# A change to a kernel

A Trainium2 kernel in Tile for eight cores. Each change is traced through the code before it is run; then its result is given, and at the end why.

## The inputs

From the reference program:

~~~python
kernel_name = 'mk_vit_tower_d1_tok_img1024_r4_0c5a11'
~~~

The reference program's inputs, by name, type and shape, before any split over the cores:

~~~text
x: bfloat16 [16, 3, 96, 96]
L0_tok_weight: bfloat16 [256, 768]
L0_tok_class_token: bfloat16 [1, 1, 256]
L0_tok_pos_embedding: bfloat16 [1, 1, 256]
L0_attn_Wqkv: bfloat16 [256, 768]
L0_attn_Wout: bfloat16 [256, 256]
L0_attn_bout: bfloat16 [256]
L0_ffn_w_q: bfloat16 [256, 512]
L0_ffn_w_k: bfloat16 [256, 512]
L0_ffn_w_gate: bfloat16 [256, 64]
L0_ffn_value_experts: bfloat16 [8, 8, 256, 64]
L0_ffn_output_experts: bfloat16 [8, 8, 64, 256]
~~~

## The kernel

This version passes the check below.

~~~python
import numpy as np
import ml_dtypes
from concourse import bass, mybir
BF = mybir.dt.bfloat16
F32 = mybir.dt.float32
ALU = mybir.AluOpType
ACT = mybir.ActivationFunctionType
AX = mybir.AxisListType
NEG = -1.0e30
MAGIC = 12582912.0
P = 37
T = 74
def input_shard_spec():
    return {"x": (("core_a", "core_b", "hbm"), None, None, None)}
def _consts():
    bf = ml_dtypes.bfloat16
    def pack(items):
        cols, parts, off = {}, [], 0
        for name, a in items:
            full = np.zeros((128, a.shape[1]), np.float32)
            full[: a.shape[0]] = a
            cols[name] = (off, a.shape[0], a.shape[1])
            off += a.shape[1]
            parts.append(full)
        return np.concatenate(parts, 1).astype(bf), cols
    perm = np.zeros((72, 72))
    for b in range(2):
        for c in range(3):
            for h in range(6):
                for s in range(2):
                    perm[b * 36 + c * 12 + h * 2 + s, (c * 2 + s) * 12 + b * 6 + h] = 1
    a_items = [("perm", perm), ("eye6", np.eye(6)), ("ident", np.eye(128))]
    i2 = np.zeros((P, 128))
    i2[:, :P] = np.eye(P)
    i2[:, 64 : 64 + P] = np.eye(P)
    k = np.arange(P)
    onesb = np.zeros((128, 128))
    onesb[:P, :P] = 1
    onesb[64 : 64 + P, 64 : 64 + P] = 1
    i2x = np.zeros((128, P))
    i2x[:P] = np.eye(P)
    i2x[64 : 64 + P] = np.eye(P)
    swp = np.zeros((128, 128))
    for r in range(128):
        swp[r ^ 1, r] = 1
    sel = np.zeros((2, 128, 128))
    for u in range(2):
        for q in range(128):
            sel[u, 2 * (q % 64) + u, q] = 1
    l2 = np.zeros((2, T))
    l2[0] = 1
    l2[1, 0] = 1
    l2[1, P] = 1
    b_items = [
        ("i2", i2),
        ("mkq", np.where(k[:, None] > k[None, :], NEG, 0.0)),
        ("mqk", np.where(k[None, :] > k[:, None], NEG, 0.0)),
        ("onesb", onesb),
        ("i2x", i2x),
        ("swp", swp),
        ("sel0", sel[0]),
        ("sel1", sel[1]),
        ("l2", l2),
        ("rev", np.tile(8.0 - np.arange(8), (128, 1))),
    ]
    ca, acols = pack(a_items)
    i = np.arange(8, dtype=np.float32)
    theta = np.power(np.float32(10000.0), np.float32(-2.0) * (i - np.float32(1.0)) / np.float32(16)).astype(np.float32)
    ang = np.arange(P, dtype=np.float32)[:, None] * theta[None, :]
    cos, sin = np.cos(ang), np.sin(ang)
    r = np.arange(128)
    pair = (r % 16) // 2
    sgn = np.where(r % 2 == 0, -1.0, 1.0)
    ct = np.tile(cos[:, pair].T, (1, 2))
    st = np.tile((sin[:, pair] * sgn[None, :]).T, (1, 2))
    cs = np.where((r % 32 < 16)[:, None], ct, st)
    cb, bcols = pack(b_items + [("ct", ct), ("st", st), ("cs", cs)])
    return ca, acols, cb, bcols
def kernel(tc, ins, outs):
    nc = tc.nc
    ca_np, acols, cb_np, bcols = _consts()
    ca_d = nc.inline_tensor(ca_np, name="ca_const")
    cb_d = nc.inline_tensor(cb_np, name="cb_const")
    x = ins["x"]
    with (
        tc.sbuf_pool(name="sb", bufs=1) as sb,
        tc.psum_pool(name="ps", bufs=1) as pp,
    ):
      with tc.manual_schedule():
        def ps(name, shape, bank, dt=F32):
            return pp.tile(shape, dt, name=name, offset=bank * 2048)
        def st(name, shape, dt=BF):
            return sb.tile(shape, dt, name=name)
        mm = nc.tensor.matmul
        V_ = nc.vector
        S_ = nc.scalar
        G_ = nc.gpsimd
        X = st("X", [72, 768])
        CA = st("CA", list(ca_np.shape))
        W = st("W", [128, 2, 768])
        Wqkv = st("Wqkv", [128, 2, 768])
        R2 = st("R2", [2, 256])
        CB = st("CB", list(cb_np.shape))
        Wo = st("Wo", [128, 4, 256])
        Bo = st("Bo", [1, 256])
        Wg = st("Wg", [128, 2, 64])
        Wq = st("Wq", [128, 2, 512])
        Wk = st("Wk", [128, 2, 512])
        V = st("V", [128, 4, 8, 4, 64])
        V2 = st("V2", [128, 4, 4, 4, 128])
        O = st("O", [128, 32, 256])
        S_.preload_act_table_set("natural_log_exp_and_others")
        dma = nc.sync.dma_start
        tw = ins["L0_tok_weight"].rearrange("(c p) n -> p c n", c=2)
        wor = ins["L0_attn_Wout"].rearrange("(c j r) n -> j r c n", j=4, r=16)
        vr = ins["L0_ffn_value_experts"].rearrange("e h (p c) k -> e p h (c k)", c=4)
        orr = ins["L0_ffn_output_experts"].rearrange("e (g h) k d -> g (h k) e d", h=2)
        Ov = O[:].rearrange("p (g e) d -> p g e d", g=4)
        pc = lambda n: ins[n].rearrange("(p c) n -> p c n", c=2)
        def load_v(e):
            dma(out=V[64 * (e % 2) : 64 * (e % 2) + 64, e // 2].rearrange("p h c k -> p h (c k)"), in_=vr[e])
        def load_wo(j):
            dma(out=Wo[32 * j : 32 * j + 16], in_=wor[j])
        dma(out=X[:], in_=x.rearrange("b c (h s p) w -> (b c h s) (p w)", s=2, p=8))
        S_.dma_start(out=CA[:], in_=ca_d[:, :])
        dma(out=W[:, 0], in_=tw[:, 0])
        S_.dma_start(out=W[:, 1], in_=tw[:, 1])
        wz = st("wz", [128, 512])
        V_.memset(wz[:, 0:256].bitcast(F32), 0.0)
        V_.memset(wz[:, 256:512].bitcast(F32), 0.0)
        onef = st("onef", [128, 128], F32)
        G_.memset(onef[:], 1.0)
        ones = st("ones", [128, 128])
        G_.memset(ones[:], 1.0)
        oneb = st("oneb", [128, 128])
        G_.memset(oneb[:], 1.0 / 256)
        eps6 = st("eps6", [128, 2], F32)
        G_.memset(eps6[:, 0:1], 1e-6)
        G_.memset(eps6[:, 1:2], 1e-5)
        xTs, sqs = [], []
        for i in range(2):
            xT = st(f"xT{i}", [128, 2, 2, 64])
            G_.memset(xT[:, :, :, 36:64].bitcast(F32), 0.0)
            xTs.append(xT)
            sqs.append(st(f"sq{i}", [128, 2, 2, 64]))
        v1 = st("v1", [128, 272])
        G_.memset(v1[:, 256:272], 0.0)
        G_.memset(Wo[:].bitcast(F32), 0.0)
        dma(out=Wqkv[:], in_=pc("L0_attn_Wqkv"))
        dma(out=CB[:], in_=cb_d[:, :])
        dma(out=R2[0:1, :], in_=ins["L0_tok_pos_embedding"][0])
        dma(out=R2[1:2, :], in_=ins["L0_tok_class_token"][0])
        dma(out=Wq[:], in_=pc("L0_ffn_w_q"))
        load_wo(0)
        load_wo(1)
        dma(out=Wk[:], in_=pc("L0_ffn_w_k"))
        load_wo(2)
        load_wo(3)
        load_v(0)
        dma(out=Bo[:], in_=ins["L0_attn_bout"].rearrange("(o n) -> o n", o=1))
        dma(out=Wg[:], in_=pc("L0_ffn_w_gate"))
        for e in range(1, 8):
            load_v(e)
        for g in range(4):
            dma(out=Ov[:, g], in_=orr[g])
        def ca(name, rows=None, hi=None):
            o, r, n = acols[name]
            return CA[0 : (rows or r), o : o + (hi or n)]
        def cb(name, rows=None):
            o, r, n = bcols[name]
            return CB[0 : (rows or r), o : o + n]
        ident = ca("ident")
        warm = ps("warm", [128, 512], 5)
        def fill(n, cols=512):
            for _ in range(n):
                mm(warm[:, 0:cols], lhsT=wz[:, 0:128], rhs=wz[:, 0:cols], start=True, stop=True)
        A = st("A", [72, 6])
        X2 = st("X2", [72, 6, 128])
        Xw = X[:].rearrange("r (p w q) -> r w p q", p=8, w=6)
        X2w = X2[:].rearrange("r w (p q) -> r w p q", p=8)
        V_.tensor_reduce(out=A[:], in_=Xw, axis=AX.XY, op=ALU.max, apply_absolute_value=True)
        S_.copy(out=X2w[:, 0:4], in_=Xw[:, 0:4])
        G_.tensor_copy(out=X2w[:, 4:6], in_=Xw[:, 4:6])
        idp = st("idp", [64, 64, 2])
        G_.tensor_copy(out=idp[:], in_=ca("ident", rows=64, hi=64).unsqueeze(2).broadcast_to([64, 64, 2]))
        psA = ps("psA", [6, 72], 3, BF)
        psX = ps("psX", [128, 6, 72], 2, BF)
        psU = ps("psU", [128, 1], 6)
        psW = [ps("psW0", [128, 3, 256], 0, BF), ps("psW1", [128, 3, 256], 1, BF)]
        psB = ps("psB", [128, 2, 6, 12], 4)
        WA = st("WA", [128, 2, 768])
        U16 = mybir.dt.uint16
        def wabs(c):
            V_.tensor_scalar(out=WA[:, c].bitcast(U16), in0=W[:, c].bitcast(U16), scalar1=0x7FFF, scalar2=None, op0=ALU.bitwise_and)
        def wsum(c):
            for g in range(6):
                mm(psU[:], lhsT=WA[:, c, g * 128 : g * 128 + 128], rhs=ones[:, 0:1], start=(c == 0 and g == 0), stop=(c == 1 and g == 5))
        def wtrans(c, gs):
            for g in gs:
                ch, s = g // 2, g % 2
                src = W[:, c, s * 384 : (s + 1) * 384].rearrange("o (n t) -> o t n", t=3)[:, ch]
                nc.tensor.transpose(out=psW[g // 3][:, g % 3, c * 128 : (c + 1) * 128], in_=src, identity=ident)
        fill(6)
        fill(1, 256)
        nc.tensor.transpose(out=psA[:], in_=A[:], identity=ca("perm"))
        for w in range(6):
            nc.tensor.transpose(out=psX[:, w], in_=X2[:, w], identity=ca("perm"))
        wabs(0)
        wtrans(0, range(6))
        M = st("M", [6, 12])
        V_.tensor_reduce(out=M[:], in_=psA[:].rearrange("w (g n) -> w n g", g=6), axis=AX.X, op=ALU.max)
        XS = st("XS", [128, 6, 72])
        S_.copy(out=XS[:], in_=psX[:])
        XTs = st("XTs", [128, 6, 72])
        Ms = st("Ms", [6, 2, 12], F32)
        V_.tensor_scalar(out=Ms[:, 1], in0=M[:], scalar1=1e-8, scalar2=1.0 / 127.0, op0=ALU.max, op1=ALU.mult)
        wabs(1)
        V_.reciprocal(out=Ms[:, 0], in_=Ms[:, 1])
        D = st("D", [6, 2, 6, 12], F32)
        def dexp(u, eng):
            eng.tensor_tensor(
                out=D[:, u], in0=Ms[:, u].unsqueeze(1).broadcast_to([6, 6, 12]),
                in1=ca("eye6").unsqueeze(2).broadcast_to([6, 6, 12]), op=ALU.mult,
            )
        def bcast(u):
            mm(psB[:, u].rearrange("p w n -> p (w n)"), lhsT=onef[0:6, :], rhs=D[:, u].rearrange("r w n -> r (w n)"), start=True, stop=True)
        dexp(0, V_)
        dexp(1, G_)
        V_.tensor_tensor(out=XTs[:], in0=XS[:], in1=XS[:], op=ALU.mult)
        wsum(0)
        wsum(1)
        bcast(0)
        asum = st("asum", [128, 1], F32)
        V_.tensor_copy(out=asum[:], in_=psU[:])
        MS = ps("MS", [128, 512], 2)
        psS, psM2 = MS[:, 128:129], MS[:, 0:72]
        wtrans(1, range(3))
        mm(psS, lhsT=onef[:], rhs=asum[:], start=True, stop=True)
        wtrans(1, range(3, 6))
        for g in range(6):
            mm(psM2.rearrange("p (w n) -> p w n", w=6), lhsT=ones[:], rhs=XTs[:].rearrange("p w (g n) -> p g w n", g=6)[:, g], start=(g == 0), stop=(g == 5))
        r0 = st("r0", [128, 72], F32)
        S_.activation(out=r0[:], in_=psM2, func=ACT.Ln, scale=1.0 / 768.0, bias=eps6[:, 0:1])
        S_.activation(out=r0[:], in_=r0[:], func=ACT.Exp, scale=-0.5)
        th = st("th", [128, 3], F32)
        nw = 1.0 / (256 * 768)
        U32 = mybir.dt.uint32
        Y = st("Y", [128, 6, 72], F32)
        V_.tensor_tensor(
            out=Y[:].rearrange("p g (n w) -> p w g n", w=6),
            in0=XS[:].rearrange("p w (g n) -> p w g n", g=6),
            in1=psB[:, 0].unsqueeze(2).broadcast_to([128, 6, 6, 12]),
            op=ALU.mult,
        )
        V_.tensor_scalar(out=th[:, 0:1], in0=psS, scalar1=0.5 * nw, scalar2=0.5e-5, op0=ALU.mult, op1=ALU.max)
        V_.tensor_scalar(out=th[:, 1:2], in0=psS, scalar1=-0.5 * nw, scalar2=-0.5e-5, op0=ALU.mult, op1=ALU.min)
        V_.tensor_scalar(out=th[:, 2:3], in0=psS, scalar1=0.5 * nw, scalar2=0.5e-5, op0=ALU.mult, op1=ALU.max)
        V_.tensor_scalar(out=th[:, 0:2].bitcast(U32), in0=th[:, 0:2].bitcast(U32), scalar1=1, scalar2=None, op0=ALU.bitwise_or)
        V_.tensor_scalar(out=Y[:], in0=Y[:], scalar1=MAGIC, scalar2=MAGIC - 128.0, op0=ALU.add, op1=ALU.max)
        XTq = st("XTq", [128, 6, 72])
        V_.tensor_scalar(out=XTq[:], in0=Y[:], scalar1=MAGIC + 127.0, scalar2=MAGIC, op0=ALU.min, op1=ALU.subtract)
        WT = st("WT", [128, 3, 256])
        G1 = st("G1", [128, 6, 256])
        G2 = st("G2", [128, 6, 256])
        S_.copy(out=WT[:], in_=psW[0][:])
        S_.activation(out=G1[:, 3:5], in_=psW[1][:, 0:2], func=ACT.Sign, bias=th[:, 1:2])
        S_.activation(out=G2[:, 3:5], in_=psW[1][:, 0:2], func=ACT.Sign, bias=th[:, 0:1])
        fill(4)
        bcast(1)
        psC = ps("psC", [128, 2, T], 3)
        for c in range(2):
            mm(psC[:, c], lhsT=R2[:].rearrange("r (o c) -> r c o", c=2)[:, c], rhs=cb("l2"), start=True, stop=True)
        hb = st("hb", [128, 2, T])
        h1 = st("h1", [128, 2, T], F32)
        psP = ps("psP", [128, 2, 512], 6)
        def tproj(G, gs, first=False, last=False):
            for g in gs:
                for c in range(2):
                    mm(psP[:, c, 0:72], lhsT=G[:, g].rearrange("p (o c) -> p c o", c=2)[:, c], rhs=XTq[:, g],
                       start=(first and g == gs[0]), stop=(last and g == gs[-1]))
        fill(2)
        V_.tensor_scalar(out=G1[:, 0:3], in0=WT[:], scalar1=th[:, 0:1], scalar2=2.0, op0=ALU.is_gt, op1=ALU.mult)
        V_.tensor_scalar(out=G2[:, 0:3], in0=WT[:], scalar1=th[:, 1:2], scalar2=-2.0, op0=ALU.is_lt, op1=ALU.mult)
        V_.tensor_scalar(out=G1[:, 5], in0=psW[1][:, 2], scalar1=th[:, 0:1], scalar2=2.0, op0=ALU.is_gt, op1=ALU.mult)
        V_.tensor_scalar(out=G2[:, 5], in0=psW[1][:, 2], scalar1=th[:, 1:2], scalar2=-2.0, op0=ALU.is_lt, op1=ALU.mult)
        tproj(G1, (0, 1, 2), first=True)
        tproj(G1, (3, 4))
        tproj(G2, (0, 1, 2))
        tproj(G1, (5,))
        tproj(G2, (3, 4))
        tproj(G2, (5,), last=True)
        S_.copy(out=h1[:], in_=psC[:])
        S_.copy(out=hb[:], in_=psC[:])
        dq = st("dq", [128, 72], F32)
        V_.scalar_tensor_tensor(
            out=dq[:].rearrange("p (n w) -> p w n", w=6), in0=psB[:, 1], scalar=th[:, 2:3],
            in1=r0[:].rearrange("p (w n) -> p w n", w=6), op0=ALU.mult, op1=ALU.mult,
        )
        fill(2)
        tp = st("tp", [128, 2, 72], F32)
        V_.tensor_tensor(out=tp[:], in0=psP[:, :, 0:72], in1=dq[:].unsqueeze(1).broadcast_to([128, 2, 72]), op=ALU.mult)
        pv = lambda t: t[:].rearrange("p c (b t) -> p c b t", b=2)[:, :, :, 1:P]
        tpv = tp[:].rearrange("p c (b t) -> p c b t", b=2)
        V_.tensor_tensor(out=pv(hb), in0=tpv, in1=pv(h1), op=ALU.add)
        WX = [st(f"WX{i}", [128, 2, 4, 4, 32]) for i in range(2)]
        def pad(dst, half, src_off, swap):
            d = dst[:].rearrange("p c m j (f r) -> p c f (m j) r", f=2)[:, :, half]
            w = Wqkv[:, :, src_off : src_off + 256].rearrange("p c (h r) -> p c h r", h=16)
            if not swap:
                G_.tensor_copy(out=d, in_=w)
            else:
                d = d.rearrange("p c h (i t) -> p c t h i", t=2)
                w = w.rearrange("p c h (i t) -> p c t h i", t=2)
                for c in range(2):
                    for t in range(2):
                        G_.tensor_copy(out=d[:, c, t], in_=w[:, c, 1 - t])
        pad(WX[1], 0, 256, False)
        pad(WX[1], 1, 256, False)
        pad(WX[0], 0, 0, False)
        pad(WX[0], 1, 0, True)
        Z = st("Z", [64, 64, 64])
        G_.tensor_copy(out=Z[:].bitcast(F32), in_=idp[:].bitcast(F32).broadcast_to([64, 64, 32]))
        gv = st("gv", [128, 32, 2, 64])
        G_.memset(gv[:].rearrange("p i b t -> p (i b) t")[:, :, 36:64].bitcast(F32), 0.0)
        for a in range(4):
            for u in range(2):
                G_.tensor_copy(
                    out=V2[:, a].bitcast(F32).rearrange("p c f (u k) -> p c f u k", u=2)[:, :, :, u],
                    in_=V[:, a].bitcast(F32).rearrange("p (c u) f k -> p c u f k", u=2)[:, :, u],
                )
        def ln_center(h, i, bank):
            psm = ps(f"psm{i}", [128, T], bank)
            for c in range(2):
                mm(psm[:], lhsT=oneb[:], rhs=h[:, c], start=(c == 0), stop=(c == 1))
            V_.tensor_tensor(
                out=xTs[i][:, :, :, 0:P], in0=h[:].rearrange("p c (b t) -> p c b t", b=2),
                in1=psm[:].rearrange("p (b t) -> p b t", b=2).unsqueeze(1).broadcast_to([128, 2, 2, P]), op=ALU.subtract,
            )
            V_.tensor_tensor(out=sqs[i][:], in0=xTs[i][:], in1=xTs[i][:], op=ALU.mult)
        def ln_var(i, bank):
            sq = sqs[i]
            psv = ps(f"psvr{i}", [128, T + 1], bank)
            for c in range(2):
                mm(psv[:, 0:T].rearrange("p (b t) -> p b t", b=2), lhsT=oneb[:], rhs=sq[:, c, :, 0:P], start=(c == 0), stop=(c == 1))
            for c in range(2):
                mm(psv[:, T : T + 1], lhsT=sq[:, c].rearrange("p b t -> p (b t)"), rhs=oneb[:, 0:1], start=(c == 0), stop=(c == 1))
            return psv
        def ln_rstd(psv, i):
            rs = st(f"rs{i}", [128, T + 1], F32)
            S_.activation(out=rs[:], in_=psv[:], func=ACT.Ln, bias=eps6[:, 1:2])
            S_.activation(out=rs[:], in_=rs[:], func=ACT.Exp, scale=-0.5)
            return rs
        fill(2)
        ln_center(hb, 0, 0)
        V_.tensor_tensor(out=pv(h1), in0=tpv, in1=pv(h1), op=ALU.add)
        xT = xTs[0]
        xTf = [xT[:, c].rearrange("p b t -> p (b t)") for c in range(2)]
        xTt = [xT[:, c, :, 0:P] for c in range(2)]
        fl = lambda t: t[:].rearrange("p m b t -> p m (b t)")
        psK = ps("psK", [128, 4, T], 2)
        psQ = ps("psQ", [128, 4, T], 3)
        psKs = ps("psKs", [128, 4, T], 4)
        def proj(dst, lhs, rhs):
            for m in range(4):
                for c in range(2):
                    mm(dst[:, m].rearrange("p (b t) -> p b t", b=2), lhsT=lhs(m, c), rhs=rhs[c], start=(c == 0), stop=(c == 1))
        wx = lambda W_: (lambda m, c: W_[:, c, m].rearrange("p j r -> p (j r)"))
        fill(2)
        proj(psK, wx(WX[1]), xTt)
        psvr0 = ln_var(0, 1)
        proj(psQ, wx(WX[0]), xTt)
        qu = st("qu", [128, 4, 2, P])
        ku = st("ku", [128, 4, 2, P])
        qr = st("qr", [128, 4, 2, P])
        kr = st("kr", [128, 4, 2, P])
        m1 = st("m1", [128, 4, 2, P])
        m2 = st("m2", [128, 4, 2, P])
        r25 = st("r25", [128, 1], F32)
        tab = lambda n: cb(n).unsqueeze(1).broadcast_to([128, 4, T])
        S_.copy(out=fl(ku), in_=psK[:])
        rs = ln_rstd(psvr0, 0)
        mm(psKs[:], lhsT=cb("swp"), rhs=fl(ku), start=True, stop=True)
        V_.tensor_tensor(out=fl(m1), in0=fl(ku), in1=tab("ct"), op=ALU.mult)
        V_.tensor_tensor(out=fl(qu), in0=psQ[:], in1=rs[:, 0:T].unsqueeze(1).broadcast_to([128, 4, T]), op=ALU.mult)
        V_.tensor_scalar(out=r25[:], in0=rs[:, T : T + 1], scalar1=0.25, scalar2=None, op0=ALU.mult)
        V_.tensor_tensor(out=fl(m2), in0=psKs[:], in1=tab("st"), op=ALU.mult)
        V_.tensor_tensor(out=kr[:], in0=m1[:], in1=m2[:], op=ALU.add)
        V_.tensor_tensor(out=fl(qr), in0=fl(qu), in1=tab("cs"), op=ALU.mult)
        fill(2)
        psV = ps("psV", [128, 256], 2)
        for c in range(2):
            mm(psV[:], lhsT=xTf[c], rhs=Wqkv[:, c, 512:768], start=(c == 0), stop=(c == 1))
        S_.activation(out=v1[:, 0:256], in_=psV[:], func=ACT.Copy, scale=rs[:, T : T + 1])
        zer = wz[:, 0:148].rearrange("p (m n) -> p m n", m=4)
        mask = cb("mkq", rows=128).unsqueeze(1).broadcast_to([128, 4, P])
        def pair(name, bank):
            t = ps(name, [128, 2, 512], bank)
            return t, [t[:, i, 0:148].rearrange("p (m n) -> p m n", m=4) for i in range(2)]
        def init(tv, rhs):
            for v in tv:
                mm(v, lhsT=cb("i2", rows=128), rhs=rhs, start=True, stop=False, skip_group_check=True)
        def scores(tvs, q, k, K, js):
            for c in range(4):
                for j, tv in zip(js, tvs):
                    for b in range(2):
                        mm(tv[b * 64 : b * 64 + P, c], lhsT=k[32 * j : 32 * j + K, c, b], rhs=q[32 * j : 32 * j + K, c, b],
                           start=False, stop=(c == 3 and b == 1), skip_group_check=True)
        def expo(e, i, t):
            S_.activation(out=e[:, 2 * i : 2 * i + 2].rearrange("p j m n -> p j (m n)"), in_=t[:, :, 0:148], func=ACT.Exp, scale=r25[:])
        eu = st("eu", [128, 4, 4, P])
        er = st("er", [128, 4, 4, P])
        suA, suAv = pair("suA", 6)
        suB, suBv = pair("suB", 0)
        init(suAv, zer)
        init(suBv, zer)
        fill(3)
        scores(suAv + suBv, qu, ku, 16, range(4))
        expo(eu, 0, suA)
        expo(eu, 1, suB)
        srA, srAv = pair("srA", 2)
        init(srAv, mask)
        fill(1)
        scores(srAv, qr, kr, 32, (0, 1))
        expo(er, 0, srA)
        srB, srBv = pair("srB", 6)
        init(srBv, mask)
        scores(srBv, qr, kr, 32, (2, 3))
        expo(er, 1, srB)
        psD = ps("psD", [128, 2, 512], 0)
        for j in range(4):
            for b in range(2):
                r = slice(b * 64, b * 64 + P)
                mm(psD[32 * j : 32 * j + 32, b, 0:148], lhsT=ones[r, 0:32], rhs=eu[r, j].rearrange("p m n -> p (m n)"), start=True, stop=True, skip_group_check=True)
        rd = st("rd", [128, 2, 148], F32)
        S_.activation(out=rd[:], in_=psD[:, :, 0:148], func=ACT.Ln)
        S_.activation(out=rd[:], in_=rd[:], func=ACT.Exp, scale=-1.0)
        psY = ps("psY", [128, 2, 512], 2)
        fill(1)
        for j2 in range(2):
            for c in range(4):
                for j in (2 * j2, 2 * j2 + 1):
                    for b in range(2):
                        r = slice(b * 64, b * 64 + P)
                        hd = 4 * c + j
                        mm(psY[32 * j : 32 * j + 32, b, c * P : c * P + P], lhsT=v1[r, 16 * hd : 16 * hd + 32], rhs=er[r, j, c], start=True, stop=True, skip_group_check=True)
        yT = st("yT", [128, 4, 2, P])
        V_.tensor_tensor(
            out=yT[:].rearrange("p c b t -> p b c t"), in0=psY[:, :, 0:148].rearrange("p b (c t) -> p b c t", c=4),
            in1=rd[:].rearrange("p b (c t) -> p b c t", c=4), op=ALU.mult,
        )
        psO = ps("psO", [128, 2, 512], 6)
        for c in range(2):
            mm(psO[:, c, 0:T], lhsT=Bo[:].rearrange("r (o c) -> r c o", c=2)[:, c], rhs=ones[0:1, 0:T], start=True, stop=False)
        fill(3)
        for c in range(2):
            for m in range(4):
                mm(psO[:, c, 0:T], lhsT=Wo[:, m].rearrange("p (o c) -> p c o", c=2)[:, c], rhs=yT[:, m].rearrange("p b t -> p (b t)"), start=False, stop=(m == 3))
        hb2 = st("hb2", [128, 2, T])
        h2 = st("h2", [128, 2, T], F32)
        V_.tensor_tensor(out=hb2[:], in0=psO[:, :, 0:T], in1=h1[:], op=ALU.add)
        fill(2)
        ln_center(hb2, 1, 0)
        x2 = xTs[1]
        x2f = [x2[:, c].rearrange("p b t -> p (b t)") for c in range(2)]
        x2t = [x2[:, c, :, 0:P] for c in range(2)]
        psG = ps("psG", [128, 8, 8], 1)
        psq = ps("psq", [128, 4, T], 2)
        psk = ps("psk", [128, 4, T], 3)
        psx = ps("psx", [128, 4, T], 5)
        fill(2)
        for c in range(2):
            mm(psG[:], lhsT=x2f[c], rhs=Wg[:, c], start=(c == 0), stop=(c == 1))
        for f in range(4):
            mm(psx[:, f].rearrange("p (b t) -> p b t", b=2), lhsT=cb(f"sel{f // 2}"), rhs=x2t[f % 2], start=True, stop=True)
        psvr1 = ln_var(1, 4)
        proj(psq, lambda m, c: Wq[:, c, m * 128 : (m + 1) * 128], x2t)
        proj(psk, lambda m, c: Wk[:, c, m * 128 : (m + 1) * 128], x2t)
        x4 = st("x4", [128, 4, T])
        S_.copy(out=x4[:], in_=psx[:])
        rs2 = ln_rstd(psvr1, 1)
        ml = st("ml", [128, 8], F32)
        eq = st("eq", [128, 8, 8], F32)
        key = st("key", [128, 8, 8], F32)
        m8 = st("m8", [128, 8], F32)
        ge = st("ge", [128, 8], F32)
        gm = st("gm", [128, 4, 8, 2])
        q2 = st("q2", [128, 4, 2, P])
        k2 = st("k2", [128, 4, 2, P])
        rb = rs2[:, 0:T].unsqueeze(1).broadcast_to([128, 4, T])
        V_.tensor_reduce(out=ml[:], in_=psG[:], axis=AX.X, op=ALU.max)
        V_.tensor_tensor(out=eq[:], in0=psG[:], in1=ml[:].unsqueeze(2).broadcast_to([128, 8, 8]), op=ALU.subtract)
        V_.tensor_tensor(out=h2[:], in0=psO[:, :, 0:T], in1=h1[:], op=ALU.add)
        V_.scalar_tensor_tensor(out=key[:], in0=eq[:], scalar=0.0, in1=cb("rev").unsqueeze(1).broadcast_to([128, 8, 8]), op0=ALU.is_ge, op1=ALU.mult)
        V_.tensor_scalar(out=ge[:], in0=ml[:], scalar1=rs2[:, T : T + 1], scalar2=-1.0, op0=ALU.mult, op1=ALU.mult)
        V_.tensor_reduce(out=m8[:], in_=key[:], axis=AX.X, op=ALU.max)
        S_.activation(out=ge[:], in_=ge[:], func=ACT.Exp)
        V_.tensor_tensor(out=eq[:], in0=key[:], in1=m8[:].unsqueeze(2).broadcast_to([128, 8, 8]), op=ALU.is_equal)
        V_.tensor_scalar(out=ge[:], in0=ge[:], scalar1=1.0, scalar2=None, op0=ALU.add)
        V_.reciprocal(out=ge[:], in_=ge[:])
        V_.tensor_tensor(out=gm[:].rearrange("p c e t -> p c t e"), in0=eq[:].rearrange("p (c t) e -> p c t e", t=2), in1=ge[:].rearrange("p (c t) -> p c t", t=2).unsqueeze(3).broadcast_to([128, 4, 2, 8]), op=ALU.mult)
        V_.tensor_tensor(out=fl(q2), in0=psq[:], in1=rb, op=ALU.mult)
        V_.tensor_tensor(out=fl(k2), in0=psk[:], in1=rb, op=ALU.mult)
        exp_of = lambda i: i // 8 * 8 + 2 * (i % 4) + i // 4 % 2
        vt = st("vt", [128, 32, T])
        gB = st("gB", [128, 32, T])
        vals = st("vals", [128, 4, 128])
        oT = st("oT", [128, 4, 2, P])
        GO = st("GO", [128, 32, T])
        ea = st("ea", [128, 2, 4, P])
        rd2 = st("rd2", [128, 2, 148], F32)
        gT = st("gT", [64, T])
        nm = st("nm", [128, 2, 4])
        DD = st("DD", [128, 2, 4, P])
        def values(c, bank):
            t = ps(f"psvt{c}", [128, 8, 128], bank)
            for a in range(4):
                for f in range(4):
                    for rho in range(2):
                        mm(t[:, 4 * rho + a, 0:T], lhsT=V2[64 * rho : 64 * rho + 64, a, c, f],
                           rhs=x4[64 * rho : 64 * rho + 64, f], start=(f == 0), stop=(f == 3), skip_group_check=True)
            return t
        def vevac(eng, c, t):
            eng(out=vt[:, 8 * c : 8 * c + 8], in_=t[:, :, 0:T])
        def gates(blk):
            t = ps(f"psgb{blk}", [128, 4, 128], (4, 5)[blk % 2])
            i0 = blk * 4
            for i in range(4):
                e = exp_of(i0 + i)
                mm(t[:, i, 0:T], lhsT=Z[:, 2 * e : 2 * e + 2].rearrange("r a k -> r (a k)"), rhs=gT[:], start=True, stop=True)
            S_.copy(out=gB[:, i0 : i0 + 4], in_=t[:, :, 0:T])
        bt = lambda ap: ap.rearrange("p i (b t) -> p i b t", b=2)
        def gated(blk, eng):
            i0 = blk * 4
            eng.tensor_tensor(out=gv[:, i0 : i0 + 4, :, 0:P], in0=bt(vt[:, i0 : i0 + 4]), in1=bt(gB[:, i0 : i0 + 4]), op=ALU.mult)
        def esum(c):
            psE = ps(f"psE{c}", [128, 128], 0)
            for i in range(8):
                mm(psE[:], lhsT=gv[:, 8 * c + i].rearrange("p b t -> p (b t)"), rhs=ident, start=(i == 0), stop=(i == 7))
            S_.activation(out=vals[:, c], in_=psE[:], func=ACT.Copy, scale=rs2[:, T : T + 1])
        def combine(c, eng):
            V_.tensor_tensor(out=oT[:, c], in0=pso[c][:, :, 0:P], in1=rd2[:, :, c * P : c * P + P], op=ALU.mult)
            eng.tensor_tensor(out=GO[:, c * 8 : c * 8 + 8], in0=gB[:, c * 8 : c * 8 + 8], in1=oT[:, c].rearrange("p b t -> p (b t)").unsqueeze(1).broadcast_to([128, 8, T]), op=ALU.mult)
        def project(c):
            for u in range(2):
                for i in range(8 * c, 8 * c + 8):
                    mm(psF[:, u], lhsT=O[:, exp_of(i)].rearrange("p (d c) -> p c d", c=2)[:, u], rhs=GO[:, i], start=(i == 8), stop=(i == 31), skip_group_check=True)
        t0 = values(0, 0)
        vevac(S_.copy, 0, t0)
        t1 = values(1, 6)
        psGT = ps("psGT", [64, 2, 64], 4, BF)
        nc.tensor.transpose(out=psGT[:].rearrange("p b t -> p (b t)"), in_=gm[:].rearrange("p c e t -> p (c e t)"), identity=ident)
        S_.copy(out=gT[:].rearrange("p (b t) -> p b t", b=2), in_=psGT[:, :, 0:P])
        gates(0)
        gates(1)
        gated(0, G_)
        vevac(S_.copy, 1, t1)
        t2 = values(2, 0)
        ss = ps("ss", [128, 2, 512], 2)
        sv = lambda p, o: ss[:, p, o : o + 148].rearrange("p (m n) -> p m n", m=4)
        for o, m, lhs, rhs in ((0, "mqk", q2, k2), (148, "mkq", k2, q2)):
            for p in range(2):
                mm(sv(p, o), lhsT=cb("i2", rows=128), rhs=cb(m, rows=128).unsqueeze(1).broadcast_to([128, 4, P]), start=True, stop=False, skip_group_check=True)
            for c in range(4):
                for p in range(2):
                    for b in range(2):
                        mm(sv(p, o)[b * 64 : b * 64 + P, c], lhsT=lhs[64 * p : 64 * p + 64, c, b], rhs=rhs[64 * p : 64 * p + 64, c, b],
                           start=False, stop=(o == 0 and c == 3 and b == 1), skip_group_check=True)
        gated(1, V_)
        V_.tensor_reduce(out=nm[:], in_=ss[:, :, 0:148].rearrange("p f (m n) -> p f m n", m=4), axis=AX.X, op=ALU.max, negate=True)
        G_.tensor_tensor(
            out=DD[:].rearrange("p f c n -> p (f c) n"), in0=cb("i2x").unsqueeze(1).broadcast_to([128, 8, P]),
            in1=nm[:].rearrange("p f c -> p (f c)").unsqueeze(2).broadcast_to([128, 8, P]), op=ALU.mult,
        )
        gates(2)
        gates(3)
        gated(2, G_)
        gated(3, V_)
        t3 = values(3, 6)
        for p in range(2):
            mm(sv(p, 148), lhsT=cb("onesb"), rhs=DD[:, p], start=False, stop=True, skip_group_check=True)
        S_.activation(out=ea[:].rearrange("p f m n -> p f (m n)"), in_=ss[:, :, 148:296], func=ACT.Exp, scale=0.125)
        vevac(S_.copy, 2, t2)
        vevac(V_.tensor_copy, 3, t3)
        esum(0)
        gates(4)
        gates(5)
        gated(4, V_)
        gated(5, V_)
        psd = ps("psd", [128, 2, 512], 2)
        for p in range(2):
            for b in range(2):
                r = slice(b * 64, b * 64 + P)
                mm(psd[64 * p : 64 * p + 64, b, 0:148], lhsT=ones[r, 0:64], rhs=ea[r, p].rearrange("p m n -> p (m n)"), start=True, stop=True, skip_group_check=True)
        S_.activation(out=rd2[:], in_=psd[:, :, 0:148], func=ACT.Ln)
        S_.activation(out=rd2[:], in_=rd2[:], func=ACT.Exp, scale=-1.0)
        pso = {}
        def attend(c):
            pso[c] = ps(f"pso{c}", [128, 2, 512], (6, 2)[c % 2])
            for p in range(2):
                for b in range(2):
                    r = slice(b * 64, b * 64 + P)
                    mm(pso[c][64 * p : 64 * p + 64, b, 0:P], lhsT=vals[r, c, 64 * p : 64 * p + 64], rhs=ea[r, p, c], start=True, stop=True, skip_group_check=True)
        psF = ps("psF", [128, 2, 512], 4)[:, :, 0:T]
        attend(0)
        esum(1)
        gates(6)
        gates(7)
        combine(0, G_)
        attend(1)
        gated(6, V_)
        gated(7, V_)
        esum(2)
        combine(1, V_)
        attend(2)
        esum(3)
        combine(2, V_)
        project(1)
        attend(3)
        project(2)
        combine(3, V_)
        project(0)
        project(3)
        resT = st("resT", [128, 2, T])
        V_.tensor_tensor(out=resT[:], in0=psF, in1=h2[:], op=ALU.add)
        psR = ps("psR", [T, 2, 128], 6, BF)
        for u in range(2):
            nc.tensor.transpose(out=psR[:, u], in_=resT[:, u], identity=ident)
        res = st("res", [T, 256])
        S_.copy(out=res[:].rearrange("t (d c) -> t c d", c=2), in_=psR[:])
      every = st("every", [T, 8, 256])
      with tc.collective(replica_groups=[list(range(8))], shared_outs=[every[:]], sems=1) as cc:
          (recv,) = cc.sems
          inc = cc.remote_dma_broadcast_einops(every[:], res[:], remote_sem=recv, repeat="R p f -> S p R f")
          cc.wait_inc(recv, inc, acquire=[every[:]])
      ov = outs[0].rearrange("(r b) t d -> (b t) r d", b=2)
      nc.sync.dma_start(out=ov[:, 0:4], in_=every[:, 0:4])
      S_.dma_start(out=ov[:, 4:8], in_=every[:, 4:8])
~~~

## The check

Each version is built for the chip and then run in the instruction-level simulator with its race detector on. The run must end, and the outputs must be finite and agree with the reference within bounds. A version can fail by a data race, a semaphore race, a deadlock, NaN or inf, wrong values, a read of memory that it has not written, or a refusal by the build. The simulator fills memory that was never written with NaN and refuses most reads of bytes that still belong to an earlier tile. Tile gives a tile its slot at its first write; tiles of one tag take their slots in the order in which the code first writes them, while other ready work may be reordered; a deadlock over slots is found when the kernel is built.

## Change 1, to the kernel above

~~~diff
--- before.py
+++ after.py
@@ -181,8 +181,11 @@
         V_.tensor_reduce(out=A[:], in_=Xw, axis=AX.XY, op=ALU.max, apply_absolute_value=True)
         S_.copy(out=X2w[:, 0:4], in_=Xw[:, 0:4])
         G_.tensor_copy(out=X2w[:, 4:6], in_=Xw[:, 4:6])
-        idp = st("idp", [64, 64, 2])
-        G_.tensor_copy(out=idp[:], in_=ca("ident", rows=64, hi=64).unsqueeze(2).broadcast_to([64, 64, 2]))
+        idp = st("idp", [128, 64, 2])
+        o = acols["ident"][0]
+        for u in range(2):
+            r = slice(64 * u, 64 * u + 64)
+            G_.tensor_copy(out=idp[r], in_=CA[r, o + 64 * u : o + 64 * u + 64].unsqueeze(2).broadcast_to([64, 64, 2]))
         psA = ps("psA", [6, 72], 3, BF)
         psX = ps("psX", [128, 6, 72], 2, BF)
         psU = ps("psU", [128, 1], 6)
@@ -201,7 +204,7 @@
                 src = W[:, c, s * 384 : (s + 1) * 384].rearrange("o (n t) -> o t n", t=3)[:, ch]
                 nc.tensor.transpose(out=psW[g // 3][:, g % 3, c * 128 : (c + 1) * 128], in_=src, identity=ident)
         fill(6)
-        fill(1, 256)
+        fill(1, 128)
         nc.tensor.transpose(out=psA[:], in_=A[:], identity=ca("perm"))
         for w in range(6):
             nc.tensor.transpose(out=psX[:, w], in_=X2[:, w], identity=ca("perm"))
@@ -233,15 +236,14 @@
         asum = st("asum", [128, 1], F32)
         V_.tensor_copy(out=asum[:], in_=psU[:])
         MS = ps("MS", [128, 512], 2)
-        psS, psM2 = MS[:, 128:129], MS[:, 0:72]
+        psM2 = MS[:, 0:72]
+        psS = ps("psS", [128, 1], 3)[:]
         wtrans(1, range(3))
         mm(psS, lhsT=onef[:], rhs=asum[:], start=True, stop=True)
         wtrans(1, range(3, 6))
         for g in range(6):
             mm(psM2.rearrange("p (w n) -> p w n", w=6), lhsT=ones[:], rhs=XTs[:].rearrange("p w (g n) -> p g w n", g=6)[:, g], start=(g == 0), stop=(g == 5))
         r0 = st("r0", [128, 72], F32)
-        S_.activation(out=r0[:], in_=psM2, func=ACT.Ln, scale=1.0 / 768.0, bias=eps6[:, 0:1])
-        S_.activation(out=r0[:], in_=r0[:], func=ACT.Exp, scale=-0.5)
         th = st("th", [128, 3], F32)
         nw = 1.0 / (256 * 768)
         U32 = mybir.dt.uint32
@@ -264,7 +266,9 @@
         G2 = st("G2", [128, 6, 256])
         S_.copy(out=WT[:], in_=psW[0][:])
         S_.activation(out=G1[:, 3:5], in_=psW[1][:, 0:2], func=ACT.Sign, bias=th[:, 1:2])
+        S_.activation(out=r0[:], in_=psM2, func=ACT.Ln, scale=1.0 / 768.0, bias=eps6[:, 0:1])
         S_.activation(out=G2[:, 3:5], in_=psW[1][:, 0:2], func=ACT.Sign, bias=th[:, 0:1])
+        S_.activation(out=r0[:], in_=r0[:], func=ACT.Exp, scale=-0.5)
         fill(4)
         bcast(1)
         psC = ps("psC", [128, 2, T], 3)
@@ -318,10 +322,11 @@
         pad(WX[1], 1, 256, False)
         pad(WX[0], 0, 0, False)
         pad(WX[0], 1, 0, True)
-        Z = st("Z", [64, 64, 64])
-        G_.tensor_copy(out=Z[:].bitcast(F32), in_=idp[:].bitcast(F32).broadcast_to([64, 64, 32]))
-        gv = st("gv", [128, 32, 2, 64])
-        G_.memset(gv[:].rearrange("p i b t -> p (i b) t")[:, :, 36:64].bitcast(F32), 0.0)
+        Z = st("Z", [128, 64, 64])
+        G_.tensor_copy(out=Z[:].bitcast(F32), in_=idp[:].bitcast(F32).broadcast_to([128, 64, 32]))
+        gv = st("gv", [128, 32, T])
+        gs = st("gs", [128, 16, 2, 64])
+        G_.memset(gs[:].rearrange("p i b t -> p (i b) t")[:, :, 36:64].bitcast(F32), 0.0)
         for a in range(4):
             for u in range(2):
                 G_.tensor_copy(
@@ -413,13 +418,11 @@
         suB, suBv = pair("suB", 0)
         init(suAv, zer)
         init(suBv, zer)
-        fill(3)
         scores(suAv + suBv, qu, ku, 16, range(4))
         expo(eu, 0, suA)
         expo(eu, 1, suB)
         srA, srAv = pair("srA", 2)
         init(srAv, mask)
-        fill(1)
         scores(srAv, qr, kr, 32, (0, 1))
         expo(er, 0, srA)
         srB, srBv = pair("srB", 6)
@@ -432,8 +435,9 @@
                 r = slice(b * 64, b * 64 + P)
                 mm(psD[32 * j : 32 * j + 32, b, 0:148], lhsT=ones[r, 0:32], rhs=eu[r, j].rearrange("p m n -> p (m n)"), start=True, stop=True, skip_group_check=True)
         rd = st("rd", [128, 2, 148], F32)
-        S_.activation(out=rd[:], in_=psD[:, :, 0:148], func=ACT.Ln)
-        S_.activation(out=rd[:], in_=rd[:], func=ACT.Exp, scale=-1.0)
+        V_.reciprocal(out=rd[:, 0], in_=psD[:, 0, 0:148])
+        S_.activation(out=rd[:, 1], in_=psD[:, 1, 0:148], func=ACT.Ln)
+        S_.activation(out=rd[:, 1], in_=rd[:, 1], func=ACT.Exp, scale=-1.0)
         psY = ps("psY", [128, 2, 512], 2)
         fill(1)
         for j2 in range(2):
@@ -476,8 +480,10 @@
         proj(psq, lambda m, c: Wq[:, c, m * 128 : (m + 1) * 128], x2t)
         proj(psk, lambda m, c: Wk[:, c, m * 128 : (m + 1) * 128], x2t)
         x4 = st("x4", [128, 4, T])
+        rs2 = st("rs2", [128, T + 1], F32)
+        S_.activation(out=rs2[:], in_=psvr1[:], func=ACT.Ln, bias=eps6[:, 1:2])
         S_.copy(out=x4[:], in_=psx[:])
-        rs2 = ln_rstd(psvr1, 1)
+        S_.activation(out=rs2[:], in_=rs2[:], func=ACT.Exp, scale=-0.5)
         ml = st("ml", [128, 8], F32)
         eq = st("eq", [128, 8, 8], F32)
         key = st("key", [128, 8, 8], F32)
@@ -487,18 +493,16 @@
         q2 = st("q2", [128, 4, 2, P])
         k2 = st("k2", [128, 4, 2, P])
         rb = rs2[:, 0:T].unsqueeze(1).broadcast_to([128, 4, T])
-        V_.tensor_reduce(out=ml[:], in_=psG[:], axis=AX.X, op=ALU.max)
-        V_.tensor_tensor(out=eq[:], in0=psG[:], in1=ml[:].unsqueeze(2).broadcast_to([128, 8, 8]), op=ALU.subtract)
-        V_.tensor_tensor(out=h2[:], in0=psO[:, :, 0:T], in1=h1[:], op=ALU.add)
+        V_.tensor_reduce(out=ml[:], in_=psG[:], axis=AX.X, op=ALU.max, negate=True)
+        V_.tensor_tensor(out=eq[:], in0=psG[:], in1=ml[:].unsqueeze(2).broadcast_to([128, 8, 8]), op=ALU.add)
         V_.scalar_tensor_tensor(out=key[:], in0=eq[:], scalar=0.0, in1=cb("rev").unsqueeze(1).broadcast_to([128, 8, 8]), op0=ALU.is_ge, op1=ALU.mult)
-        V_.tensor_scalar(out=ge[:], in0=ml[:], scalar1=rs2[:, T : T + 1], scalar2=-1.0, op0=ALU.mult, op1=ALU.mult)
         V_.tensor_reduce(out=m8[:], in_=key[:], axis=AX.X, op=ALU.max)
-        S_.activation(out=ge[:], in_=ge[:], func=ACT.Exp)
         V_.tensor_tensor(out=eq[:], in0=key[:], in1=m8[:].unsqueeze(2).broadcast_to([128, 8, 8]), op=ALU.is_equal)
-        V_.tensor_scalar(out=ge[:], in0=ge[:], scalar1=1.0, scalar2=None, op0=ALU.add)
-        V_.reciprocal(out=ge[:], in_=ge[:])
+        S_.activation(out=ge[:], in_=ml[:], func=ACT.Exp, scale=rs2[:, T : T + 1])
+        S_.activation(out=ge[:], in_=ge[:], func=ACT.Ln, bias=onef[:, 0:1])
+        S_.activation(out=ge[:], in_=ge[:], func=ACT.Exp, scale=-1.0)
+        V_.tensor_tensor(out=fl(q2), in0=psq[:], in1=rb, op=ALU.mult)
         V_.tensor_tensor(out=gm[:].rearrange("p c e t -> p c t e"), in0=eq[:].rearrange("p (c t) e -> p c t e", t=2), in1=ge[:].rearrange("p (c t) -> p c t", t=2).unsqueeze(3).broadcast_to([128, 4, 2, 8]), op=ALU.mult)
-        V_.tensor_tensor(out=fl(q2), in0=psq[:], in1=rb, op=ALU.mult)
         V_.tensor_tensor(out=fl(k2), in0=psk[:], in1=rb, op=ALU.mult)
         exp_of = lambda i: i // 8 * 8 + 2 * (i % 4) + i // 4 % 2
         vt = st("vt", [128, 32, T])
@@ -508,53 +512,72 @@
         GO = st("GO", [128, 32, T])
         ea = st("ea", [128, 2, 4, P])
         rd2 = st("rd2", [128, 2, 148], F32)
-        gT = st("gT", [64, T])
+        gT = st("gT", [128, T])
         nm = st("nm", [128, 2, 4])
         DD = st("DD", [128, 2, 4, P])
-        def values(c, bank):
-            t = ps(f"psvt{c}", [128, 8, 128], bank)
-            for a in range(4):
+        bt = lambda ap: ap.rearrange("p i (b t) -> p i b t", b=2)
+        def values(c, t, aa):
+            for a in aa:
                 for f in range(4):
                     for rho in range(2):
                         mm(t[:, 4 * rho + a, 0:T], lhsT=V2[64 * rho : 64 * rho + 64, a, c, f],
                            rhs=x4[64 * rho : 64 * rho + 64, f], start=(f == 0), stop=(f == 3), skip_group_check=True)
-            return t
         def vevac(eng, c, t):
             eng(out=vt[:, 8 * c : 8 * c + 8], in_=t[:, :, 0:T])
-        def gates(blk):
-            t = ps(f"psgb{blk}", [128, 4, 128], (4, 5)[blk % 2])
-            i0 = blk * 4
+        def gates(c):
+            t = [ps(f"psgb{c}{rho}", [128, 4, 128], 4 + rho) for rho in range(2)]
             for i in range(4):
-                e = exp_of(i0 + i)
-                mm(t[:, i, 0:T], lhsT=Z[:, 2 * e : 2 * e + 2].rearrange("r a k -> r (a k)"), rhs=gT[:], start=True, stop=True)
-            S_.copy(out=gB[:, i0 : i0 + 4], in_=t[:, :, 0:T])
-        bt = lambda ap: ap.rearrange("p i (b t) -> p i b t", b=2)
-        def gated(blk, eng):
-            i0 = blk * 4
-            eng.tensor_tensor(out=gv[:, i0 : i0 + 4, :, 0:P], in0=bt(vt[:, i0 : i0 + 4]), in1=bt(gB[:, i0 : i0 + 4]), op=ALU.mult)
+                for rho in range(2):
+                    e = exp_of(c * 8 + rho * 4 + i)
+                    r = slice(64 * rho, 64 * rho + 64)
+                    mm(t[rho][:, i, 0:T], lhsT=Z[r, 2 * e : 2 * e + 2].rearrange("r a k -> r (a k)"), rhs=gT[r], start=True, stop=True, skip_group_check=True)
+            for rho in range(2):
+                i0 = c * 8 + rho * 4
+                S_.copy(out=gB[:, i0 : i0 + 4], in_=t[rho][:, :, 0:T])
+        def gated(c, rho, eng):
+            i0 = c * 8 + rho * 4
+            eng.tensor_tensor(out=gv[:, i0 : i0 + 4], in0=vt[:, i0 : i0 + 4], in1=gB[:, i0 : i0 + 4], op=ALU.mult)
+        def gsum(c, eng):
+            i0 = c * 8
+            eng.tensor_tensor(out=gs[:, 4 * c : 4 * c + 4, :, 0:P], in0=bt(gv[:, i0 : i0 + 4]), in1=bt(gv[:, i0 + 4 : i0 + 8]), op=ALU.add)
         def esum(c):
-            psE = ps(f"psE{c}", [128, 128], 0)
-            for i in range(8):
-                mm(psE[:], lhsT=gv[:, 8 * c + i].rearrange("p b t -> p (b t)"), rhs=ident, start=(i == 0), stop=(i == 7))
+            psE = ps(f"psE{c}", [128, 128], c % 2)
+            for i in range(4):
+                mm(psE[:], lhsT=gs[:, 4 * c + i].rearrange("p b t -> p (b t)"), rhs=ident, start=(i == 0), stop=(i == 3))
             S_.activation(out=vals[:, c], in_=psE[:], func=ACT.Copy, scale=rs2[:, T : T + 1])
+        pso = {}
+        def attend(c):
+            pso[c] = ps(f"pso{c}", [128, 2, 512], (6, 2)[c % 2])
+            for p in range(2):
+                for b in range(2):
+                    r = slice(b * 64, b * 64 + P)
+                    mm(pso[c][64 * p : 64 * p + 64, b, 0:P], lhsT=vals[r, c, 64 * p : 64 * p + 64], rhs=ea[r, p, c], start=True, stop=True, skip_group_check=True)
         def combine(c, eng):
             V_.tensor_tensor(out=oT[:, c], in0=pso[c][:, :, 0:P], in1=rd2[:, :, c * P : c * P + P], op=ALU.mult)
             eng.tensor_tensor(out=GO[:, c * 8 : c * 8 + 8], in0=gB[:, c * 8 : c * 8 + 8], in1=oT[:, c].rearrange("p b t -> p (b t)").unsqueeze(1).broadcast_to([128, 8, T]), op=ALU.mult)
         def project(c):
             for u in range(2):
                 for i in range(8 * c, 8 * c + 8):
-                    mm(psF[:, u], lhsT=O[:, exp_of(i)].rearrange("p (d c) -> p c d", c=2)[:, u], rhs=GO[:, i], start=(i == 8), stop=(i == 31), skip_group_check=True)
-        t0 = values(0, 0)
+                    mm(psF[:, u], lhsT=O[:, exp_of(i)].rearrange("p (d c) -> p c d", c=2)[:, u], rhs=GO[:, i], start=(i == 0), stop=(i == 31), skip_group_check=True)
+        vp = lambda c, bank: ps(f"psvt{c}", [128, 8, 128], bank)
+        t0 = vp(0, 0)
+        values(0, t0, range(4))
         vevac(S_.copy, 0, t0)
-        t1 = values(1, 6)
-        psGT = ps("psGT", [64, 2, 64], 4, BF)
-        nc.tensor.transpose(out=psGT[:].rearrange("p b t -> p (b t)"), in_=gm[:].rearrange("p c e t -> p (c e t)"), identity=ident)
+        t1 = vp(1, 6)
+        values(1, t1, (0, 1))
+        psGT = ps("psGT", [128, 2, 64], 4)
+        for u in range(2):
+            mm(psGT[64 * u : 64 * u + 64].rearrange("p b t -> p (b t)"), lhsT=gm[:].rearrange("p c e t -> p (c e t)"), rhs=ident, start=True, stop=True, skip_group_check=True)
+        values(1, t1, (2, 3))
         S_.copy(out=gT[:].rearrange("p (b t) -> p b t", b=2), in_=psGT[:, :, 0:P])
+        vevac(V_.tensor_copy, 1, t1)
         gates(0)
-        gates(1)
-        gated(0, G_)
-        vevac(S_.copy, 1, t1)
-        t2 = values(2, 0)
+        gated(0, 0, V_)
+        gated(0, 1, V_)
+        gsum(0, V_)
+        t2 = vp(2, 0)
+        values(2, t2, range(4))
+        vevac(S_.copy, 2, t2)
         ss = ps("ss", [128, 2, 512], 2)
         sv = lambda p, o: ss[:, p, o : o + 148].rearrange("p (m n) -> p m n", m=4)
         for o, m, lhs, rhs in ((0, "mqk", q2, k2), (148, "mkq", k2, q2)):
@@ -565,27 +588,27 @@
                     for b in range(2):
                         mm(sv(p, o)[b * 64 : b * 64 + P, c], lhsT=lhs[64 * p : 64 * p + 64, c, b], rhs=rhs[64 * p : 64 * p + 64, c, b],
                            start=False, stop=(o == 0 and c == 3 and b == 1), skip_group_check=True)
-        gated(1, V_)
         V_.tensor_reduce(out=nm[:], in_=ss[:, :, 0:148].rearrange("p f (m n) -> p f m n", m=4), axis=AX.X, op=ALU.max, negate=True)
         G_.tensor_tensor(
             out=DD[:].rearrange("p f c n -> p (f c) n"), in0=cb("i2x").unsqueeze(1).broadcast_to([128, 8, P]),
             in1=nm[:].rearrange("p f c -> p (f c)").unsqueeze(2).broadcast_to([128, 8, P]), op=ALU.mult,
         )
-        gates(2)
-        gates(3)
-        gated(2, G_)
-        gated(3, V_)
-        t3 = values(3, 6)
+        gates(1)
+        gated(1, 0, V_)
+        gated(1, 1, V_)
+        gsum(1, V_)
+        V_.tensor_tensor(out=h2[:], in0=psO[:, :, 0:T], in1=h1[:], op=ALU.add)
+        t3 = vp(3, 6)
+        values(3, t3, range(4))
+        esum(0)
         for p in range(2):
             mm(sv(p, 148), lhsT=cb("onesb"), rhs=DD[:, p], start=False, stop=True, skip_group_check=True)
         S_.activation(out=ea[:].rearrange("p f m n -> p f (m n)"), in_=ss[:, :, 148:296], func=ACT.Exp, scale=0.125)
-        vevac(S_.copy, 2, t2)
         vevac(V_.tensor_copy, 3, t3)
-        esum(0)
-        gates(4)
-        gates(5)
-        gated(4, V_)
-        gated(5, V_)
+        gates(2)
+        esum(1)
+        gated(2, 0, G_)
+        gated(2, 1, V_)
         psd = ps("psd", [128, 2, 512], 2)
         for p in range(2):
             for b in range(2):
@@ -593,32 +616,26 @@
                 mm(psd[64 * p : 64 * p + 64, b, 0:148], lhsT=ones[r, 0:64], rhs=ea[r, p].rearrange("p m n -> p (m n)"), start=True, stop=True, skip_group_check=True)
         S_.activation(out=rd2[:], in_=psd[:, :, 0:148], func=ACT.Ln)
         S_.activation(out=rd2[:], in_=rd2[:], func=ACT.Exp, scale=-1.0)
-        pso = {}
-        def attend(c):
-            pso[c] = ps(f"pso{c}", [128, 2, 512], (6, 2)[c % 2])
-            for p in range(2):
-                for b in range(2):
-                    r = slice(b * 64, b * 64 + P)
-                    mm(pso[c][64 * p : 64 * p + 64, b, 0:P], lhsT=vals[r, c, 64 * p : 64 * p + 64], rhs=ea[r, p, c], start=True, stop=True, skip_group_check=True)
-        psF = ps("psF", [128, 2, 512], 4)[:, :, 0:T]
+        gates(3)
         attend(0)
-        esum(1)
-        gates(6)
-        gates(7)
-        combine(0, G_)
         attend(1)
-        gated(6, V_)
-        gated(7, V_)
+        gsum(2, V_)
+        gated(3, 0, V_)
+        gated(3, 1, V_)
+        gsum(3, V_)
+        combine(0, V_)
         esum(2)
+        esum(3)
         combine(1, V_)
+        psFt = ps("psF", [128, 2, 512], 4)
+        psF = psFt[:, :, 0:T]
+        project(0)
         attend(2)
-        esum(3)
+        attend(3)
         combine(2, V_)
         project(1)
-        attend(3)
+        combine(3, V_)
         project(2)
-        combine(3, V_)
-        project(0)
         project(3)
         resT = st("resT", [128, 2, T])
         V_.tensor_tensor(out=resT[:], in0=psF, in1=h2[:], op=ALU.add)
~~~

### Trace

1. The hunks in order.
 - `idp` grows to [128, 64, 2] and is filled by two GpSimd copies; `fill(1, 128)` shortens one warm-up.
 - `psS` moves to its own tile in bank 3; `psM2` stays in bank 2; the `r0` Ln moves between the Sign activations and its Exp behind them.
 - `Z` grows to 128 partitions; `gv` becomes [128, 32, T]; `gs` [128, 16, 2, 64] is new.
 - Two `fill` calls go; `rd` is split between VectorE and ScalarE.
 - `rs2` is written inline; the gate chain uses a negated maximum and Ln/Exp; `h2` leaves this place.
 - `gT` has 128 partitions; `values`, `gates`, `gated`, `esum` are rewritten, `gsum` is new and `attend` moves up, over banks 0-1, 6-7, 4, 5 and 2-3.
 - The tail is reordered; `h2` comes back after `gsum(1, V_)`; `project` starts at `i == 0`.

2. Does `idp` hold identities in both halves? For u=1 the source is `CA[64:128, o+64 : o+128]`, the lower right block of the 128-wide identity, so idp[64+q, n] is 1 exactly when q = n. `Z` spreads it over 32 F32 words per entry, which is 64 bf16. Both halves are written before use. Closed.

3. Is bank 3 free for `psS`? `psA` there is read by the `M` reduction early on VectorE. The three `th` reads of `psS` come in the code before the `psC` matmuls write bank 3. `psM2` is read in bank 2 by the later Ln, and the next bank 2 tile, `psK`, is written much later. `dq`, the reader of `r0`, is still after the Exp. Lifetimes nest properly here.

4. `rd`: VectorE reads `psD[:, 0, 0:148]`, bank 0, and ScalarE reads `psD[:, 1, 0:148]`, bank 1. The Trainium skill's PSUM page puts collisions at bank and quadrant, so two banks are safe. Rows 0-127 are covered by four 32-row outputs. The formula is still 1/x in both halves.

5. Gate values: `ml` is now minus the maximum, and `eq` adds it, giving exactly 0 at the maximum as before. `ge` becomes exp(-max*rstd), then ln(ge + 1) with `onef[:, 0:1]` as F32 bias, then exp of the negative: the same sigmoid. `rs2` gets Ln from all 75 columns of `psvr1`, then Exp, before `ge`. Finite and equal.

6. Is the `psGT` matmul legal? lhsT is [128, 64], rhs is ident [128, 128], and the output is rows 64u to 64u+63 by 128 columns in bank 4. It equals the transpose of `gm`, twice. `gT` rows 0-127 are written by the ScalarE copy before `gates(0)`. Bank 4's earlier tile `psvr1` was read by the `rs2` Ln. Legal and written.

7. `gates(c)`: rho 0 contracts rows 0-63 into bank 4, rho 1 rows 64-127 into bank 5. Different row tiles use different banks, as the PSUM page demands. Middle trip c=1, rho=1, i=2: index 14, `exp_of(14)` = 8 + 4 + 1 = 13, Z columns 26-27. Last: c=3, rho=1, i=3 gives index 31, `exp_of(31)` = 24 + 6 + 1 = 31, Z columns 62-63. In range.

8. `gsum` adds gv[8c..8c+3] to gv[8c+4..8c+7], and `esum` sums four products instead of eight, so the total over eight holds. `gs` columns 36-63 are zeroed and 0-36 written. `psE` alternates banks 0 and 1 after `t2` is evacuated. `project(0)` comes first and starts at `i == 0`. Consistent.

9. Now the moved `h2`. The line is `V_.tensor_tensor(out=h2[:], in0=psO[:, :, 0:T], in1=h1[:], op=ALU.add)`. `psO` is `ps("psO", [128, 2, 512], 6)`: bytes 12288 to 16383 of each partition, banks 6 and 7. Before the change, `h2` was issued ahead of every `values` call. Now the order is `t1 = vp(1, 6)`, `values(1, t1, (0, 1))`, `values(1, t1, (2, 3))`, `vevac(V_.tensor_copy, 1, t1)`, `gates(0)`, the gated products, `gates(1)`, `gsum(1, V_)`, then `h2`. `vp(1, 6)` is [128, 8, 128] F32, 4096 bytes at the same offset 12288. Does anything keep the `psO` bytes? No copy of `psO` exists; `hb2` is its sum with `h1` in bf16 and not what `h2` reads.

10. What do the waits become? The first write of `psvt1` takes banks 6-7 and must wait until `psO` is released, and the release depends on all its accessors, `h2` included. `h2` sits on VectorE behind `vevac(V_.tensor_copy, 1, t1)`. That copy waits for the `values(1, ...)` matmuls on TensorE, which wait for the release. The cycle is: psvt1 write, psO release, h2, vevac of t1, psvt1 write. Inside `tc.manual_schedule()` the VectorE order is as written, and the Trainium skill says that engine's queue is strict FIFO.

11. Could `h2` be hoisted? Its inputs `psO` and `h1` are ready early, so a scheduler free to reorder would escape; the manual schedule gives no such freedom on the printed lines. If instead addresses alone were tracked, `h2` would read `psvt1` values in `psO[:, 0, 0:T]`, since `t[:, 0, 0:T]` covers those bytes, which would be a read of another tile's data. That also fails.

12. Among the remaining places: `pso0` in banks 6-7 follows the evacuation of `t3`; `psd` and `pso1` in banks 2-3 follow the `ea` activation and the `rd2` Ln; `psFt` in banks 4-5 follows the `gates(3)` copies. No second interleaved lifetime appears.

13. Weighing: the arithmetic and the new operands hold up. The one fault is the late read of `psO` across the life of `psvt1`, and it holds on every run in the written order. The likeliest first symptom is a deadlock over the banks found at build, with a read of foreign bytes as the runner-up.

Verdict before the run: it deadlocks (chance of passing: 6 in 100).

### Result

The version deadlocked.

~~~text
concourse.bass_interp.DeadlockException: Deadlock detected!
Tile psvt1_651 (needed by I-652, InstMatmult from kernel.py::523) is waiting for a slot of tag 'offset=12288 bytes=4096 bufs=1 align_bytes=32' of pool 'ps' (bufs=1); all of that tag's slots are held by psO_526.
If the tiles on a line above must be live at the same time, raise bufs= for their tag or give some of them another tag.
If tiles on the same bytes must be live at the same time, give one of them other bytes, for example with offset= or a larger ring window.
Core 0, ins I-653, InstMatmult from kernel.py::523 deadlocked waiting for instruction I-652, InstMatmult from kernel.py::523 to start in instruction I-653
Core 0, ins I-654, InstMatmult from kernel.py::523 deadlocked waiting for instruction I-652, InstMatmult from kernel.py::523 to start in instruction I-654
Core 0, ins I-658, InstMatmult from kernel.py::523 deadlocked waiting for instruction I-656, InstMatmult from kernels/tile_own_2
~~~

## Trying a fix

Step 10 found this cycle: psvt1_651 is `vp(1, 6)`, first written by I-652, and psO_526 holds offset 12288, 4096 bytes, until the late `h2`. The repair must issue `h2` ahead of `vevac(V_.tensor_copy, 1, t1)`; before `t1` it still stays off the gate chain.

~~~diff
--- before.py
+++ after.py
@@ -564,4 +564,5 @@
         values(0, t0, range(4))
         vevac(S_.copy, 0, t0)
+        V_.tensor_tensor(out=h2[:], in0=psO[:, :, 0:T], in1=h1[:], op=ALU.add)
         t1 = vp(1, 6)
         values(1, t1, (0, 1))
@@ -598,5 +599,4 @@
         gated(1, 1, V_)
         gsum(1, V_)
-        V_.tensor_tensor(out=h2[:], in0=psO[:, :, 0:T], in1=h1[:], op=ALU.add)
         t3 = vp(3, 6)
         values(3, t3, range(4))
~~~

`h2` now needs only `psO` and `h1` and follows the `k2` product on VectorE, so `psO` is released without waiting for `psvt1`. No tile or byte is added. Recounting banks 0 to 7 through the new tail shows no other cycle. The remaining risk is a value error the deadlock hid, such as the extra bf16 rounding in `gsum`, and it weighs little. Chance of passing: 88 in 100.

The patched version passed the check.

The run confirms that issuing `h2` before `t1 = vp(1, 6)` cures the deadlock, with values in bounds; the patched version was not run on a chip. It does not show that this is the only place. "The repair must issue `h2` ahead of" the evacuation is too strong: an early F32 copy of `psO`, from which a late `h2` reads, would also free the bytes. Given up is the late position of `h2`, behind `gsum(1, V_)`.

## Why change 1 failed

Of tiles placed by offset on the same bytes, Tile keeps the first writes in program order, and each waits for the last use of the tiles written there earlier. A late read therefore delays the new tile, and must not itself queue behind work that needs that tile. In the first kernel `h2` preceded `t1 = values(1, 6)`.

The build stops while the instructions are being ordered, so no program exists and nothing reaches a chip.

The trace in hindsight. Steps 9 and 10 decided it. The message bears out the shared slot and its holder; that `h2` is the late accessor comes from the code, and the patched version, which moves that one line, bears it out.

Step 11's alternative, a read of `psvt1` values, is settled against: the slot is held, so the write waits. Steps 3 to 8 found no other fault, and the patched version keeps those lines.

To carry over. When a change moves a read of a PSUM tile later in a manually scheduled kernel, check whether a tile on any of the same bytes is first written in between, and whether the moved read waits, directly or through other instructions, for one that needs that new tile.
